# Transformer layer with softmax attention and a four-bit quantized gated feed-forward

A Trainium2 kernel in raw Bass, and a series of changes to it. Each change is traced through the code, then its result is given.

The kernel runs in blocks: weight preparation, normalization with query and value products, attention, and a feed-forward over 64 row tiles. In the attention block, 16 batches of four quads of heads are processed, and the tensor engine computes key scores for quad `i` while it computes max scores for quad `i + 2`. The vector engine reduces each max score from one of three `max_bank` banks into `neg_max`, and the sync engine carries the result through DRAM back into `q_stack`. The scalar engine takes exponentials and saves `pv`, and one PSUM bank, `misc`, serves the row turns, the output turns and the projection in a fixed sequence. Counting semaphores order everything: `m_ready` and `m_used` for the max banks, `misc_ready` and `misc_used` for `misc`.

## The inputs

The reference program's inputs, by name, type and shape:

~~~text
L0_attn_x: float32 [16, 512, 256]
L0_attn_w_att_val: float32 [16, 16, 16]
L0_attn_wv_w: float32 [256, 256]
L0_attn_wv_b: float32 [256]
L0_attn_out_w: float32 [256, 256]
L0_attn_out_b: float32 [256]
L0_ffn_w_gate: float32 [704, 256]
L0_ffn_w_up: float32 [704, 256]
L0_ffn_w_down: float32 [256, 704]
~~~

## The kernel

This version passes the check below. Parts that the changes do not touch are left out, as marked.

~~~python
import concourse.bass as bass
from concourse import mybir
from contextlib import ExitStack
F32 = mybir.dt.float32
F32R = mybir.dt.float32r
U32 = mybir.dt.uint32
I32 = mybir.dt.int32
ALU = mybir.AluOpType
ACT = mybir.ActivationFunctionType
AX = mybir.AxisListType
P = 128
B, T, E = 16, 512, 256
H, D = 16, 16
I = 704
TT = T // P
TILES = B * TT
HALVES = E // P
HH = H // HALVES
QUAD = 4
QUADS = H // QUAD
BLK = 16
VW = 32
KM = 96
KS = KM + 2
FK = [(k * P, min(P, I - k * P)) for k in range((I + P - 1) // P)]
CH = I // 2
EXPONENT = 0x7F800000
ROUND_ADD = (22 << 23) + (1 << 22)
ROUND_MIN = (127 << 23) + ROUND_ADD
SHIFT_MIN = 2.0 ** 22 + 2
TIE_DOWN = 1.0 - 2.0 ** -22
SCALE_MIN = 1e-12
EPS = 1e-5
def spread(ap, n):
    return ap.unsqueeze(2).broadcast_to([ap.shape[0], ap.shape[1], n])
def blocks(ap):
    return ap.rearrange("p (k n) -> p k n", n=BLK)
# ... lines 38 to 74 left out
def build(nc, x, w_att, wv_w, wv_b, out_w, out_b, w_gate, w_up, w_down, out):
    def dram(name, shape, dt):
        return nc.dram_tensor(name, shape, dt, kind="Internal").ap()
# ... lines 78 to 82 left out
    with whole:
        def sb(name, shape, dt=F32, ctx=whole):
            return ctx.enter_context(nc.sbuf_tensor(name, shape, dt))
# ... lines 86 to 110 left out
def weights_block(nc, ctx, x, w_att, wv_w, wv_b, out_w, out_b, w_gate, w_up, w_down,
                  x_all, ident, minus_half, eps, gate_up_T, down_T, out_T, out_bias,
                  qw_high, qw_low, vw_high, vw_low, v_bias):
    def sb(name, shape, dt=F32):
        return ctx.enter_context(nc.sbuf_tensor(name, shape, dt))
    def sem(name):
        return ctx.enter_context(nc.semaphore(name))
    NGU = 2 * I // P
    SPLIT, REST = I // P, I % P
# ... lines 120 to 130 left out
    bank = [ctx.enter_context(nc.psum_tensor(f"turn{k}", [P, 512], F32)) for k in range(8)]
# ... lines 132 to 144 left out
    VALUE_TURNS = HALVES * HALVES
# ... lines 146 to 153 left out
        def _(sp):
            sp.dma_start(vw[:, :, :], wv_w.rearrange("(n p) e -> p n e", p=P)).then_inc(vw_loaded, 16)
            sp.dma_start(ow[:, :, :], out_w.rearrange("(n p) e -> p n e", p=P)).then_inc(ow_loaded, 16)
            sp.dma_start(gu[:, 0:SPLIT, :], w_gate[0:SPLIT * P, :].rearrange("(r p) e -> p r e", p=P))\
              .then_inc(gu_loaded, 16)
            sp.dma_start(gu[0:REST, SPLIT, :], w_gate[SPLIT * P:I, :]).then_inc(gu_loaded, 16)
            sp.dma_start(gu[REST:P, SPLIT, :], w_up[0:P - REST, :]).then_inc(gu_loaded, 16)
            sp.dma_start(gu[:, SPLIT + 1:NGU, :], w_up[P - REST:I, :].rearrange("(r p) e -> p r e", p=P))\
              .then_inc(gu_loaded, 16)
            sp.dma_start(dn[:, :, :], w_down.rearrange("(n p) k -> p n k", p=P)).then_inc(dn_loaded, 16)
            sp.dma_start(v_bias[:, :], wv_b.partition_broadcast(P)).then_inc(bias_loaded, 16)
            sp.dma_start(out_bias[:, :], out_b.partition_broadcast(P)).then_inc(bias_loaded, 16)
            for n in range(4):
                part = B // 4
                sp.dma_start(x_all[:, n * part * TT:(n + 1) * part * TT, :],
                             x[n * part:(n + 1) * part].rearrange("b (s p) e -> p (b s) e", p=P))\
                  .then_inc(x_loaded, 16)
            sp.wait_ge(bias_loaded, 32)
            sp.wait_ge(x_loaded, 64)
        @block.gpsimd
        def _(pool):
            pool.memset(ident[:, :], 0.0).then_inc(consts, 1)
            pool.memset(qw[:, :, :], 0.0).then_inc(qw_zero, 1)
            pool.wait_ge(consts, 1)
            pool.affine_select(out=ident[:, :], in_=ident[:, :], compare_op=ALU.not_equal, fill=1.0,
                               base=0, pattern=[[-1, P]], channel_multiplier=1).then_inc(ident_made, 1)
            pool.memset(minus_half[:, :], -0.5)
            pool.memset(eps[:, :], EPS)
            pool.wait_ge(vw_loaded, 16)
            for n in range(HALVES):
                pool.tensor_copy(vw_dh[:, n, :].rearrange("p (a d h) -> p a d h", d=D, h=HH),
                                 vw[:, n, :].rearrange("p (a h d) -> p a d h", d=D, h=HH)).then_inc(vw_ordered, 1)
        @block.scalar
        def _(act):
            act.wait_ge(qw_zero, 1)
            for h in range(H):
                a, k = h // HH, h % HH
                act.dma_start(qw[k:P:HH, a, k * D:(k + 1) * D], w_att[h]).then_inc(qw_loaded, 16)
            for n, (src, dst, _, _) in enumerate(turns):
                act.wait_ge(turned, n + 1)
                rows = dst.shape[0]
                act.activation(dst, bank[n % 8][0:rows, 0:P], ACT.Copy).then_inc(moved, 1)
        @block.tensor
        def _(pe):
            pe.wait_ge(ident_made, 1)
            for n, (src, dst, steps, other) in enumerate(turns):
                if other is not None:
                    pe.wait_ge(*other)
                if steps:
                    pe.wait_ge(fp4_step, steps)
                if n >= 8:
                    pe.wait_ge(moved, n - 7)
                rows = dst.shape[0]
                pe.transpose(bank[n % 8][0:rows, 0:P], src, ident[:, :]).then_inc(turned, 1)
        @block.vector
        def _(dve):
            dve.wait_ge(gu_loaded, 64)
            flat = gu[:, :, :].rearrange("p r e -> p (r e)")
            done = fp4_quantize(dve, flat, flat, gu_work[:, :, :].rearrange("p r e -> p (r e)"),
                                gu_mag[:, :, :].rearrange("p r e -> p (r e)"),
                                scale[:, :], inverse[:, :], fp4_step, 0)
            dve.wait_ge(dn_loaded, 16)
            flat = dn[:, :, :].rearrange("p r e -> p (r e)")
            n = HALVES * I
            fp4_quantize(dve, flat, flat, gu_work[:, :, :].rearrange("p r e -> p (r e)")[:, 0:n],
                         gu_mag[:, :, :].rearrange("p r e -> p (r e)")[:, 0:n],
                         scale[:, 0:n // BLK], inverse[:, 0:n // BLK], fp4_step, done)
            dve.wait_ge(qw_loaded, 16 * H)
            turned_cols = [qw[:, a, :].rearrange("p (h e) -> p e h", e=D) for a in range(HALVES)]
            cols = [[t[:, a, :].rearrange("p (e h) -> p e h", h=HH) for t in (qw_high, qw_low)]
                    for a in range(HALVES)]
            for a in range(HALVES):
                dve.tensor_copy(cols[a][0], turned_cols[a]).then_inc(split_high, 1)
            dve.wait_ge(moved, VALUE_TURNS)
            dve.tensor_copy(vw_high[:, :, :], vw_T[:, :, :]).then_inc(split_high, 1)
            for a in range(HALVES):
                dve.wait_ge(split_high, a + 1)
                dve.tensor_tensor(cols[a][1], turned_cols[a], cols[a][0].bitcast(F32),
                                  ALU.subtract).then_inc(split_done, 1)
            dve.wait_ge(split_high, HALVES + 1)
            dve.tensor_tensor(vw_low[:, :, :], vw_T[:, :, :], vw_high[:, :, :].bitcast(F32),
                              ALU.subtract).then_inc(split_done, 1)
def prepare_block(nc, ctx, x_all, ident, minus_half, eps, x_split, q_split, values,
                  qw_high, qw_low, vw_high, vw_low, v_bias):
    def sb(name, shape, dt=F32):
        return ctx.enter_context(nc.sbuf_tensor(name, shape, dt))
    def sem(name):
        return ctx.enter_context(nc.semaphore(name))
# ... lines 242 to 250 left out
    turn_bank = [[ctx.enter_context(nc.psum_tensor(f"xt{u}{a}", [P, T], F32)) for a in range(HALVES)]
                 for u in range(2)]
    q_bank = [ctx.enter_context(nc.psum_tensor(f"qb{a}", [P, T], F32)) for a in range(HALVES)]
    v_bank = [ctx.enter_context(nc.psum_tensor(f"vb{a}", [P, E], F32)) for a in range(2)]
# ... lines 255 to 262 left out
    ROUNDS = (-3, (1, B // 2 - 2), B)
# ... lines 264 to 269 left out
        def _(pool):
            def body(n, u):
                m, w = n + 3, 1 - u
                if exists(m):
                    pool.wait_ge(mv_done, TT * m + TT)
                    wait(pool, xn_done, TT * (m - 1))
                    pool.tensor_tensor(rstd[w][:, :], mean_var[w][:, :, 1], eps[:, :], ALU.add)\
                        .then_inc(rstd_base, 1)
                    pool.wait_ge(rstd_base, m + 1)
                    pool.tensor_tensor(rstd[w][:, :], rstd[w][:, :], minus_half[:, :], ALU.pow)\
                        .then_inc(rstd_done, 1)
            rounds(pool, body, *ROUNDS)
# ... lines 282 to 336 left out
        def _(act):
            def body(n, u):
                if exists(n + 1):
                    wait(act, x_stored[1 - u], stored(n - 1, 1 - u, 2) if not isinstance(n, int) or n >= 1 else 0)
                    for a in range(HALVES):
                        act.wait_ge(x_turned, HALVES * (n + 1) + a + 1)
                        act.activation(xh[1 - u][:, a, :], turn_bank[1 - u][a][:, :], ACT.Copy).then_inc(xh_done, 1)
                if exists(n):
                    wait(act, q_stored[u], stored(n - 2, u, 2) if not isinstance(n, int) or n >= 2 else 0)
                    for a in range(HALVES):
                        act.wait_ge(q_made, HALVES * n + a + 1)
                        act.activation(qh[u][:, a, :], q_bank[a][:, :], ACT.Copy, scale=D ** -0.5)\
                           .then_inc(qh_done, 1)
            rounds(act, body, *ROUNDS)
        @block.tensor
        def _(pe):
            def turn(n, u):
                wait(pe, xl_done, HALVES * (n - 1))
                for a in range(HALVES):
                    for s in range(TT):
                        if a == 0:
                            pe.wait_ge(xn_done, TT * n + s + 1)
                        t = pe.transpose(turn_bank[u][a][:, s * P:(s + 1) * P],
                                         xn[u][:, s, a * P:(a + 1) * P], ident[:, :])
                    t.then_inc(x_turned, 1)
            def products(n, u):
                for a in range(HALVES):
                    pe.wait_ge(xl_done, HALVES * n + a + 1)
                    wait(pe, ql_done, HALVES * (n - 1) + a + 1)
                    terms = [(qw_low, xl), (qw_low, xh), (qw_high, xl), (qw_high, xh)]
                    for k, (w, xs) in enumerate(terms):
                        m = pe.matmul(q_bank[a][:, :], w[:, a, :], xs[u][:, a, :],
                                      start=(k == 0), stop=(k == len(terms) - 1))
                    m.then_inc(q_made, 1)
                for s in range(TT):
                    wait(pe, v_done, TT * n + s - 1)
                    terms = [(xs, w, a) for xs, w in ((xl, vw_low), (xl, vw_high), (xh, vw_low), (xh, vw_high))
                             for a in range(HALVES)]
                    for k, (xs, w, a) in enumerate(terms):
                        m = pe.matmul(v_bank[s % 2][:, :], xs[u][:, a, s * P:(s + 1) * P], w[:, a, :],
                                      start=(k == 0), stop=(k == len(terms) - 1))
                    m.then_inc(v_made, 1)
            def body(n, u):
                if exists(n + 1):
                    turn(n + 1, 1 - u)
                if exists(n):
                    products(n, u)
            rounds(pe, body, *ROUNDS)
        @block.sync
        def _(sp):
            def rows(t, n, hl):
                return t[bass.ds(n, 1), :, hl].rearrange("o a d h t -> (d h) (o a) t")
            def body(n, u):
                if exists(n + 1):
                    m, w = n + 1, 1 - u
                    sp.wait_ge(xl_done, HALVES * m + HALVES)
                    sp.dma_start(rows(x_split, m, 0), xh[w][:, :, :].bitcast(F32)).then_inc(x_stored[w], 16)
                    sp.dma_start(rows(x_split, m, 1), xl[w][:, :, :].bitcast(F32)).then_inc(x_stored[w], 16)
                if exists(n):
                    sp.wait_ge(ql_done, HALVES * n + HALVES)
                    sp.dma_start(rows(q_split, n, 0), qh[u][:, :, :].bitcast(F32)).then_inc(q_stored[u], 16)
                    sp.dma_start(rows(q_split, n, 1), ql[u][:, :, :].bitcast(F32)).then_inc(q_stored[u], 16)
                    sp.wait_ge(v_done, TT * n + TT)
                    sp.dma_start(values[bass.ds(n, 1)].rearrange("o s p c -> p (o s) c"), v[u][:, :, :])\
                      .then_inc(v_stored[u], 16)
            rounds(sp, body, *ROUNDS)
            for u in range(2):
                sp.wait_ge(x_stored[u], 32 * (B // 2))
                sp.wait_ge(q_stored[u], 32 * (B // 2))
                sp.wait_ge(v_stored[u], 16 * (B // 2))
def attention_block(nc, ctx, x_all, ident, out_T, out_bias, x_split, q_split, values, max_rows):
    def sb(name, shape, dt=F32):
        return ctx.enter_context(nc.sbuf_tensor(name, shape, dt))
    def pb(name, shape):
        return ctx.enter_context(nc.psum_tensor(name, shape, F32))
    def sem(name):
        return ctx.enter_context(nc.semaphore(name))
    q_stack = [sb(f"q_stack{g}", [P, QUAD, T], F32R) for g in range(QUADS)]
    x_stack = [sb(f"x_stack{g}", [P, QUAD, T], F32R) for g in range(QUADS)]
    v_dense = [sb(f"v_dense{g}", [P, TT, QUAD * D]) for g in range(QUADS)]
    v = [sb(f"v_quad{g}", [P, TT, QUAD, VW]) for g in range(QUADS)]
    probs = [sb(f"probs{j}", [P, QUAD, T]) for j in range(TT)]
    pv_rows = [sb(f"pv_rows{u}", [P, T]) for u in range(2)]
    o_rows = sb("o_rows", [P, TT, E])
    o_T = [sb(f"o_T{a}", [P, T]) for a in range(HALVES)]
    neg_max = [sb(f"neg_max{u}", [P, QUAD * TT]) for u in range(2)]
    max_cols = [sb(f"max_cols{u}", [P, 2 * QUAD * TT]) for u in range(2)]
    max_turned = [sb(f"max_turned{u}", [P, 2 * QUAD * TT]) for u in range(2)]
    recip = sb("recip", [P, TT, QUAD])
    scores = [pb(f"scores{k}", [P, T]) for k in range(3)]
    max_bank = [pb(f"max_bank{k}", [P, T]) for k in range(3)]
    pv = pb("pv", [P, T])
    misc = pb("misc", [P, T])
    stack_loaded = [sem(f"stack_loaded{g}") for g in range(QUADS)]
    max_loaded = [sem(f"max_loaded{g}") for g in range(QUADS)]
    v_loaded = [sem(f"v_loaded{g}") for g in range(QUADS)]
    STACK = 6 * 16
    zeros_set, ones_set, v_spread = sem("zeros_set"), sem("ones_set"), sem("v_spread")
    bias_added, max_stored = sem("bias_added"), sem("max_stored")
    m_ready, m_used, m_split, m_low, m_turned = (
        sem(n) for n in ("m_ready", "m_used", "m_split", "m_low", "m_turned"))
    s_ready, p_ready, pv_done, pv_saved = (
        sem(n) for n in ("s_ready", "p_ready", "pv_done", "pv_saved"))
    misc_ready, misc_used, recip_done = sem("misc_ready"), sem("misc_used"), sem("recip_done")
    LAST = B * QUADS - 1
    PRODUCTS = QUADS * QUAD * TT
    BANK = [0, 1, 2] * (PRODUCTS // 3 - 1) + [0, 1, 2, 1]
    assert len(BANK) == PRODUCTS
    def bank_of(g, k):
        at = QUAD * TT * g + k
        return BANK[at], next(d for d in range(1, PRODUCTS) if BANK[(at - d) % PRODUCTS] == BANK[at])
    def use(kind, b):
        if isinstance(b, int) and b == 0:
            return {"rows0": 0, "rows1": 1, "rows2": 2}[kind]
        if isinstance(b, int) and b == B:
            order = ("rows3", "turn0", "turn1", "proj0", "proj1")
        else:
            order = ("rows3", "turn0", "turn1", "proj0", "rows0", "proj1", "rows1", "rows2")
        return 8 * b - 5 + order.index(kind)
    IN_STEP = {(0, 2): "rows3", (0, 3): "turn0", (1, 0): "turn1", (1, 1): "proj0",
               (1, 2): "rows0", (2, 0): "proj1", (2, 2): "rows1", (3, 2): "rows2"}
    def stands(kind, first):
        return kind is not None and not (first and kind in ("rows3", "turn0", "turn1", "proj0", "proj1"))
    with nc.Block() as block:
        @block.gpsimd
        def _(pool):
            for g in range(QUADS):
                pool.memset(x_stack[g][96:KS, :, :].bitcast(F32), 1.0).then_inc(ones_set, 1)
            pool.wait_ge(ones_set, QUADS)
            for g in range(QUADS):
                pool.memset(v[g][:, :, :, D:VW], 0.0).then_inc(ones_set, 1)
            pool.wait_ge(ones_set, 2 * QUADS)
            for g in range(QUADS):
                pool.memset(v[g][:, :, :, D:D + 1], 1.0).then_inc(ones_set, 1)
            pool.wait_ge(ones_set, 3 * QUADS)
            def quad(b, g, first):
                i = QUADS * b + g
                pool.wait_ge(v_loaded[g], 16 * (b + 1))
                if not first:
                    pool.wait_ge(pv_done, TT * (i - QUADS) + TT)
                at = x_all[:, bass.ds(i, 1), :].rearrange("p o e -> p (o e)")
                pool.tensor_tensor(at, at, out_bias[:, :], ALU.add).then_inc(bias_added, 1)
                pool.tensor_copy(v[g][:, :, :, 0:D], v_dense[g][:, :, :].rearrange("p s (h d) -> p s h d", d=D))\
                    .then_inc(v_spread, 1)
            for g in range(QUADS):
                quad(0, g, True)
            with pool.Fori(1, B) as b:
                for g in range(QUADS):
                    quad(b, g, False)
        @block.sync
        def _(sp):
            def load_stacks(b, g):
                a, h0 = g * QUAD // HH, g * QUAD % HH
                for k in range(4):
                    src = q_split[bass.ds(b, 1), a, k // 2, :, h0:h0 + QUAD, :]
                    sp.dma_start(q_stack[g][D * k:D * k + D, :, :].bitcast(F32), src.rearrange("o d h t -> (o d) h t"))\
                      .then_inc(stack_loaded[g], 16)
                for k in range(2):
                    src = x_split[bass.ds(b, 1), a, :, :, h0:h0 + QUAD, :]
                    sp.dma_start(x_stack[g][2 * D * k:2 * D * k + 2 * D, :, :].bitcast(F32),
                                 src.rearrange("o l d h t -> (o l d) h t")).then_inc(stack_loaded[g], 16)
            def load_values(b, g):
                src = values[bass.ds(b, 1), :, :, g * QUAD * D:(g + 1) * QUAD * D]
                sp.dma_start(v_dense[g][:, :, :], src.rearrange("o s p c -> p (o s) c")).then_inc(v_loaded[g], 16)
            def load_maxima(i, b, g):
                sp.wait_ge(m_turned, i + 1)
                for r in range(TT):
                    sp.dma_start(max_rows[bass.ds(i, 1), :, r, :].rearrange("o c t -> (o c) t"),
                                 max_turned[g % 2][32 * r:32 * r + 32, :]).then_inc(max_stored, 16)
                sp.wait_ge(max_stored, 16 * TT * (i + 1))
                sp.dma_start(q_stack[g][96:KS, :, :].bitcast(F32),
                             max_rows[bass.ds(i, 1)].rearrange("o (l h s) r t -> (o l) h (s r t)", l=2, h=QUAD))\
                  .then_inc(max_loaded[g], 16)
            def quad(b, g, last):
                i = QUADS * b + g
                if not last:
                    sp.wait_ge(s_ready, QUAD * TT * (i + 1))
                    load_stacks(b + 1, g)
                if not (last and g >= 2):
                    load_maxima(i + 2, b + (g + 2) // QUADS, (g + 2) % QUADS)
                if not last:
                    sp.wait_ge(v_spread, i + 1)
                    load_values(b + 1, g)
            for g in range(QUADS):
                load_stacks(0, g)
                load_values(0, g)
            load_maxima(0, 0, 0)
            load_maxima(1, 0, 1)
            with sp.Fori(0, B - 1) as b:
                for g in range(QUADS):
                    quad(b, g, False)
            for g in range(QUADS):
                quad(B - 1, g, True)
        @block.tensor
        def _(pe):
            def max_scores(i, b, g, h, tiles, start):
                if h == 0 and tiles[0] == 0:
                    pe.wait_ge(stack_loaded[g], STACK * (b + 1))
                for s in tiles:
                    bank, back = bank_of(g, TT * h + s)
                    if not (start and TT * h + s < 3):
                        pe.wait_ge(m_used, QUAD * TT * i + TT * h + s - back + 1)
                    pe.matmul(max_bank[bank][:, :], q_stack[g][0:KM, h, s * P:(s + 1) * P],
                              x_stack[g][0:KM, h, :], start=True, stop=True).then_inc(m_ready, 1)
            def key_scores(i, g, j, h, start):
                bank, back = bank_of(g, QUAD * j + h)
                if not (start and j == 0 and h < 3):
                    pe.wait_ge(p_ready, QUAD * (TT * i + j) + h - back + 1)
                pe.matmul(scores[bank][:, :], x_stack[g][0:KS, h, j * P:(j + 1) * P],
                          q_stack[g][0:KS, h, :], start=True, stop=True).then_inc(s_ready, 1)
            def weigh_values(i, b, g, j, start):
                pe.wait_ge(p_ready, QUAD * (TT * i + j + 1))
                if j == 0:
                    pe.wait_ge(v_spread, i + 1)
                    if not start:
                        pe.wait_ge(pv_saved, i)
                for h in range(QUAD):
                    m = pe.matmul(pv[VW * h:VW * h + VW, :], v[g][:, j, h, :], probs[j][:, h, :],
                                  start=(j == 0), stop=(j == TT - 1))
                m.then_inc(pv_done, 1)
            def other(half, kind, b):
                k = use(kind, b)
                if half == 0 and not (isinstance(k, int) and k == 0):
                    pe.wait_ge(misc_used, k)
                if kind[:4] == "rows":
                    g = int(kind[4])
                    if half == 0:
                        pe.wait_ge(pv_saved, QUADS * (b - (g == 3)) + g + 1)
                    for s in range(2 * half, 2 * half + 2):
                        m = pe.transpose(misc[:, s * P:(s + 1) * P], pv_rows[g % 2][:, s * P:(s + 1) * P],
                                         ident[:, :])
                elif kind[:4] == "turn":
                    a = int(kind[4])
                    for s in range(2 * half, 2 * half + 2):
                        m = pe.transpose(misc[:, s * P:(s + 1) * P], o_rows[:, s, a * P:(a + 1) * P],
                                         ident[:, :])
                else:
                    t = 2 * int(kind[4]) + half
                    for a in range(HALVES):
                        m = pe.matmul(misc[:, half * E:(half + 1) * E], o_T[a][:, t * P:(t + 1) * P],
                                      out_T[:, a, :], start=(a == 0), stop=(a == HALVES - 1))
                if half == 1:
                    m.then_inc(misc_ready, 1)
            def quad(b, g, first, last):
                i = QUADS * b + g
                start = first and g == 0
                ahead = not (last and g >= 2)
                ab, ag = b + (g + 2) // QUADS, (g + 2) % QUADS
                for j in range(TT):
                    kind = IN_STEP.get((g, j))
                    if j == 0:
                        pe.wait_ge(max_loaded[g], 16 * (b + 1))
                    for h in range(QUAD):
                        if h % 2 == 0 and stands(kind, first):
                            other(h // 2, kind, b)
                        key_scores(i, g, j, h, start)
                        if ahead:
                            max_scores(i + 2, ab, ag, j, (h,), False)
                    if j > 0:
                        weigh_values(i, b, g, j - 1, start)
                    elif not start:
                        weigh_values(i - 1, b - (g == 0), (g - 1) % QUADS, TT - 1, False)
            for g in range(2):
                pe.wait_ge(zeros_set, 2 * g + 2)
                for h in range(QUAD):
                    max_scores(g, 0, g, h, range(TT), g == 0)
            pe.wait_ge(zeros_set, 2 * QUADS)
            pe.wait_ge(ones_set, 3 * QUADS)
            for g in range(QUADS):
                quad(0, g, True, False)
            with pe.Fori(1, B - 1) as b:
                for g in range(QUADS):
                    quad(b, g, False, False)
            for g in range(QUADS):
                quad(B - 1, g, False, True)
            weigh_values(LAST, B - 1, QUADS - 1, TT - 1, False)
            for kind in ("rows3", "turn0", "turn1", "proj0", "proj1"):
                for half in range(2):
                    other(half, kind, B)
        @block.scalar
        def _(act):
            def exponentials(i, g, j, start, heads):
                for h in heads:
                    act.wait_ge(s_ready, QUAD * (TT * i + j) + h + 1)
                    if not start and h == 0:
                        act.wait_ge(pv_done, TT * (i - 1) + j + 1)
                    act.activation(probs[j][:, h, :], scores[bank_of(g, QUAD * j + h)[0]][:, :], ACT.Exp).then_inc(p_ready, 1)
            def save(i, g, start):
                act.wait_ge(pv_done, TT * i + TT)
                act.activation(pv_rows[g % 2][:, :], pv[:, :], ACT.Copy).then_inc(pv_saved, 1)
            def turn(kind, b):
                act.wait_ge(misc_ready, use(kind, b) + 1)
                act.activation(o_T[int(kind[4])][:, :], misc[:, :], ACT.Copy).then_inc(misc_used, 1)
            def quad(b, g, first):
                i = QUADS * b + g
                for j in range(TT):
                    exponentials(i, g, j, first and g == 0, (0, 1))
                    kind = IN_STEP.get((g, j))
                    if stands(kind, first) and kind[:4] == "turn":
                        turn(kind, b)
                    exponentials(i, g, j, first and g == 0, (2, 3))
                    if j == 0 and not (first and g == 0):
                        save(i - 1, (g - 1) % QUADS, first)
            for g in range(QUADS):
                quad(0, g, True)
            with act.Fori(1, B) as b:
                for g in range(QUADS):
                    quad(b, g, False)
            save(LAST, QUADS - 1, False)
            turn("turn0", B)
            turn("turn1", B)
        @block.vector
        def _(dve):
            def reduce_max(i, g, h, s):
                dve.wait_ge(m_ready, QUAD * TT * i + TT * h + s + 1)
                dve.tensor_reduce(neg_max[g % 2][:, TT * h + s:TT * h + s + 1], max_bank[bank_of(g, TT * h + s)[0]][:, :],
                                  AX.X, ALU.max, negate=True).then_inc(m_used, 1)
            def max_part(part, i, g, start):
                u, n = g % 2, QUAD * TT
                if part == 0:
                    dve.wait_ge(m_used, n * (i + 1))
                    if not start:
                        dve.wait_ge(m_turned, i - 1)
                    dve.tensor_copy(max_cols[u][:, 0:n].bitcast(F32R), neg_max[u][:, :]).then_inc(m_split, 1)
                elif part == 1:
                    dve.wait_ge(m_split, i + 1)
                    dve.tensor_tensor(max_cols[u][:, n:2 * n].bitcast(F32R), neg_max[u][:, :],
                                      max_cols[u][:, 0:n], ALU.subtract).then_inc(m_low, 1)
                else:
                    dve.wait_ge(m_low, i + 1)
                    if not start:
                        dve.wait_ge(max_stored, 16 * TT * (i - 1))
                    dve.transpose(max_turned[u][:, :], max_cols[u][:, :]).then_inc(m_turned, 1)
            def other(part, kind, b):
                k = use(kind, b)
                if kind[:4] == "rows":
                    g = int(kind[4])
                    rows = misc[:, :].rearrange("p (s h c) -> p s h c", h=QUAD, c=VW)
                    if part == 0:
                        dve.wait_ge(misc_ready, k + 1)
                        dve.reciprocal(recip[:, :, :], rows[:, :, :, D]).then_inc(recip_done, 1)
                    else:
                        dve.wait_ge(recip_done, QUADS * (b - (g == 3)) + g + 1)
                        dst = o_rows[:, :, g * QUAD * D:(g + 1) * QUAD * D]\
                            .rearrange("p s (h d) -> p s h d", d=D)
                        dve.tensor_tensor(dst, rows[:, :, :, 0:D],
                                          recip[:, :, :].unsqueeze(3).broadcast_to([P, TT, QUAD, D]),
                                          ALU.mult).then_inc(misc_used, 1)
                elif part == 0:
                    dve.wait_ge(misc_ready, k + 1)
                    dve.wait_ge(bias_added, TT * b)
                    at = x_all[:, bass.ds(TT * (b - 1) + 2 * int(kind[4]), 2), :]
                    dve.tensor_tensor(at, misc[:, :].rearrange("p (s e) -> p s e", e=E), at, ALU.add)\
                       .then_inc(misc_used, 1)
            def quad(b, g, first, last):
                i = QUADS * b + g
                ahead = not (last and g >= 2)
                turning = not (last and g == 3)
                for j in range(TT):
                    kind = IN_STEP.get((g, j))
                    for s in range(TT):
                        if ahead:
                            reduce_max(i + 2, (g + 2) % QUADS, j, s)
                        if j == 0 and s < 3 and turning:
                            max_part(s, i + 1, (g + 1) % QUADS, first and g == 0)
                        if s < 2 and stands(kind, first) and kind[:4] != "turn":
                            other(s, kind, b)
            for g in range(QUADS):
                for t in (q_stack[g], x_stack[g]):
                    dve.memset(t[64:96, :, :].bitcast(F32), 0.0).then_inc(zeros_set, 1)
            for g in range(2):
                for h in range(QUAD):
                    for s in range(TT):
                        reduce_max(g, g, h, s)
                if g == 0:
                    for part in range(3):
                        max_part(part, g, g, True)
            for g in range(QUADS):
                quad(0, g, True, False)
            with dve.Fori(1, B - 1) as b:
                for g in range(QUADS):
                    quad(b, g, False, False)
            for g in range(QUADS):
                quad(B - 1, g, False, True)
            for kind in ("rows3", "proj0", "proj1"):
                for part in range(2):
                    other(part, kind, B)
def ffn_block(nc, ctx, x_all, ident, minus_half, eps, gate_up_T, down_T, out):
    def sb(name, shape, dt=F32):
        return ctx.enter_context(nc.sbuf_tensor(name, shape, dt))
    def pb(name, shape):
        return ctx.enter_context(nc.psum_tensor(name, shape, F32))
    def sem(name):
        return ctx.enter_context(nc.semaphore(name))
    def pair(name, shape, dt=F32):
        return [sb(f"{name}{u}", shape, dt) for u in range(2)]
    stats, mean_var, rstd = pair("f_stats", [P, 6]), pair("f_mean_var", [P, 2]), pair("f_rstd", [P, 1])
    xn, xq, x_T = pair("f_xn", [P, E]), pair("f_xq", [P, E]), pair("f_x_T", [P, HALVES, P])
    x_units, x_mag, x_level = pair("x_units", [P, E]), pair("x_mag", [P, E]), pair("x_level", [P, E])
    x_scale, x_inverse = pair("x_scale", [P, E // BLK]), pair("x_inverse", [P, E // BLK])
    gate = pair("gate", [P, 2, CH])
    h, hq, h_T = pair("h", [P, I]), pair("hq", [P, I]), pair("h_T", [P, len(FK), P])
    h_units, h_mag, h_level = pair("h_units", [P, I]), pair("h_mag", [P, I]), pair("h_level", [P, I])
    h_scale, h_inverse = pair("h_scale", [P, I // BLK]), pair("h_inverse", [P, I // BLK])
    gu_bank = [pb(f"gu_bank{c}", [P, CH]) for c in range(4)]
    x_bank = pb("x_bank", [P, HALVES, P])
    h_bank = [pb(f"h_bank{k}", [P, 4, P]) for k in range(2)]
    y_bank = pb("y_bank", [P, E])
    f_bn, f_mv, f_base, f_rstd, f_xn = (sem(n) for n in ("f_bn", "f_mv", "f_base", "f_rstd", "f_xn"))
    x_step, x_mag_done, x_quantized = sem("x_step"), sem("x_mag_done"), sem("x_quantized")
    h_step, h_mag_done, h_quantized = sem("h_step"), sem("h_mag_done"), sem("h_quantized")
    x_turned, x_moved, gu_made, gate_done, h_made, h_turned, h_moved, y_made, y_added = (
        sem(n) for n in ("f_x_turned", "f_x_moved", "gu_made", "gate_done", "h_made", "h_turned",
                         "h_moved", "y_made", "y_added"))
    stored = sem("y_stored")
    S = 6
    ROUNDS = (-4, (1, TILES // 2 - 2), TILES + 2)
    def exists(n):
        return not isinstance(n, int) or 0 <= n < TILES
    with nc.Block() as block:
        @block.gpsimd
        def _(pool):
            def deviation(n, u):
                pool.wait_ge(f_mv, n + 1)
                wait(pool, f_xn, n - 1)
                pool.tensor_tensor(rstd[u][:, :], mean_var[u][:, 1:2], eps[:, 0:1], ALU.add)\
                    .then_inc(f_base, 1)
                pool.wait_ge(f_base, n + 1)
                pool.tensor_tensor(rstd[u][:, :], rstd[u][:, :], minus_half[:, 0:1], ALU.pow)\
                    .then_inc(f_rstd, 1)
            def scale_back(n, level, scale, out, step, freed, freed_by, done):
                pool.wait_ge(step, S * (n + 1))
                wait(pool, freed, freed_by)
                pool.tensor_tensor(blocks(out), blocks(level), spread(scale, BLK), ALU.mult).then_inc(done, 1)
            def body(n, u):
                if exists(n):
                    scale_back(n, h_level[u][:, :], h_scale[u][:, :], hq[u][:, :], h_step,
                               h_turned, 2 * (n - 1), h_quantized)
                if exists(n + 3):
                    scale_back(n + 3, x_level[1 - u][:, :], x_scale[1 - u][:, :], xq[1 - u][:, :], x_step,
                               x_turned, n + 2, x_quantized)
                if exists(n + 4):
                    deviation(n + 4, u)
            rounds(pool, body, *ROUNDS)
        @block.vector
        def _(dve):
            def amax(n, src, scale, step, freed):
                wait(dve, freed, n - 1)
                dve.tensor_reduce(scale, blocks(src), AX.X, ALU.max, apply_absolute_value=True)\
                   .then_inc(step, 1)
            def scale_of(n, scale, step):
                dve.wait_ge(step, S * n + 1)
                dve.tensor_scalar(scale, scale, 1.0 / 6.0, SCALE_MIN, ALU.mult, ALU.max).then_inc(step, 1)
            def invert(n, scale, inverse, step):
                dve.wait_ge(step, S * n + 2)
                dve.reciprocal(inverse, scale).then_inc(step, 1)
            def in_units(n, src, inverse, units, step):
                dve.wait_ge(step, S * n + 3)
                dve.scalar_tensor_tensor(out=blocks(units), in0=blocks(src), scalar=TIE_DOWN,
                                         in1=spread(inverse, BLK), op0=ALU.mult, op1=ALU.mult)\
                   .then_inc(step, 1)
            def shift(n, mag, units, level, step, mag_done):
                dve.wait_ge(mag_done, n + 1)
                dve.scalar_tensor_tensor(out=level, in0=mag, scalar=SHIFT_MIN, in1=units,
                                         op0=ALU.max, op1=ALU.subtract).then_inc(step, 1)
# ... lines 802 to 864 left out
        def _(act):
            def magnitude(n, units, mag, step, done):
                act.wait_ge(step, S * n + 4)
                act.activation(mag, units, ACT.Abs, scale=2.0 ** 22).then_inc(done, 1)
            def body(n, u):
                if exists(n + 2):
                    act.wait_ge(x_turned, n + 3)
                    act.activation(x_T[u][:, :, :], x_bank[:, :, :], ACT.Copy).then_inc(x_moved, 1)
                if exists(n + 1):
                    for k in range(2):
                        act.wait_ge(gu_made, 4 * (n + 1) + k + 1)
                        if k == 0:
                            wait(act, h_made, 2 * n)
                        act.activation(gate[1 - u][:, k, :], gu_bank[k][:, :], ACT.Silu).then_inc(gate_done, 1)
                if exists(n):
                    magnitude(n, h_units[u][:, :], h_mag[u][:, :], h_step, h_mag_done)
                if exists(n + 3):
                    magnitude(n + 3, x_units[1 - u][:, :], x_mag[1 - u][:, :], x_step, x_mag_done)
                if exists(n - 1):
                    for k in range(2):
                        act.wait_ge(h_turned, 2 * (n - 1) + k + 1)
                        slices = FK[4 * k:4 * k + 4]
                        full = sum(w == P for _, w in slices)
                        a = act.activation(h_T[1 - u][:, 4 * k:4 * k + full, :], h_bank[k][:, 0:full, :],
                                           ACT.Copy)
                        a.then_inc(h_moved, 1)
                        if full < len(slices):
                            w = slices[-1][1]
                            act.activation(h_T[1 - u][0:w, 4 * k + full, :], h_bank[k][0:w, full, :],
                                           ACT.Copy).then_inc(h_moved, 1)
            rounds(act, body, *ROUNDS)
        MOVES = 3
# ... lines 897 to 941 left out
        def _(sp):
            rows = out.rearrange("b (s p) e -> p (b s) e", p=P)
            with sp.Fori(0, TILES) as n:
                sp.wait_ge(y_added, n + 1)
                sp.dma_start(rows[:, bass.ds(n, 1), :], x_all[:, bass.ds(n, 1), :]).then_inc(stored, 16)
            sp.wait_ge(stored, 16 * TILES)
_INS = ['L0_attn_x', 'L0_attn_w_att_val', 'L0_attn_wv_w', 'L0_attn_wv_b', 'L0_attn_out_w', 'L0_attn_out_b',
        'L0_ffn_w_gate', 'L0_ffn_w_up', 'L0_ffn_w_down']
_OUTS = [((16, 512, 256), 'float32')]
def kernel(**inputs):
# ... lines 952 to 957 left out
    for name in _INS:
        a = _np.ascontiguousarray(inputs[name])
        arrays[f"in_{name}_dram"] = a
        args.append(nc.dram_tensor(f"in_{name}_dram", a.shape, _mybir.dt.from_np(a.dtype), kind="ExternalInput").ap())
    for i, (shape, dtype) in enumerate(_OUTS):
        dt = _mybir.dt.from_np(_np.dtype(dtype))
        args.append(nc.dram_tensor(f"out_{i}_dram", shape, dt, kind="ExternalOutput").ap())
# ... lines 965 to 969 left out
~~~

## The check

Each version is built for the chip and then run in the instruction-level simulator with its race detector on. The run must end, and the outputs must be finite and agree with the reference within bounds. A version can fail by a data race (a PSUM bank conflict among them), a semaphore race, a deadlock, NaN or inf, wrong values, a read of memory that it has not written, or a refusal by the build. The simulator fills memory that was never written with NaN and refuses most reads of bytes that still belong to an earlier tile.

## Change 1, to the kernel above

~~~diff
--- before.py
+++ after.py
@@ -560,14 +560,13 @@
                     pe.wait_ge(misc_used, k)
                 if kind[:4] == "rows":
                     g = int(kind[4])
-                    if half == 0:
-                        pe.wait_ge(pv_saved, QUADS * (b - (g == 3)) + g + 1)
-                    for s in range(2 * half, 2 * half + 2):
+                    pe.wait_ge(pv_saved, QUADS * (b - (g == 3)) + g + 1)
+                    for s in range(TT):
                         m = pe.transpose(misc[:, s * P:(s + 1) * P], pv_rows[g % 2][:, s * P:(s + 1) * P],
                                          ident[:, :])
                 elif kind[:4] == "turn":
                     a = int(kind[4])
-                    for s in range(2 * half, 2 * half + 2):
+                    for s in range(TT):
                         m = pe.transpose(misc[:, s * P:(s + 1) * P], o_rows[:, s, a * P:(a + 1) * P],
                                          ident[:, :])
                 else:
~~~

In the tensor engine's `other`, each half of a "rows" or "turn" kind now transposes all `TT` column blocks into `misc`, and the "rows" kind waits on `pv_saved` in both halves. Two things are to be checked: whether the second half's transposes leave in `misc` the values its readers expect at `misc_ready`, and whether `pv_rows[g % 2]` and `o_rows` stay unchanged until those transposes have read them.

Half 0 writes blocks 0 to 3 of `misc`, and half 1 writes the same four from the same source. The uses "rows2", "rows3" and "turn0" already lay transposes over the same columns one after another, so a transpose replaces what it finds. `m.then_inc(misc_ready, 1)` sits under `if half == 1:` on the last transpose, and readers wait for `k + 1` or `use(kind, b) + 1`. They find four complete blocks.

`save` fills all of `pv_rows[g % 2]` in one activation before `pv_saved` reaches `i + 1`; half 1 waits for a count already reached. Apart from the closing "rows3", which no later `save` follows, these transposes run in quad `i + 1`, step 2. The next `save` into that buffer waits for the last `pv_done` of quad `i + 2`, issued in quad `i + 3`, and the Trainium skill's "TensorE: Matmul & The Clock Gate" page states that matmuls complete in program order.

For `o_rows`, "turn0" waits for `misc_used` at 8b - 4, past "rows3" at use 8b - 5 and the earlier rows. "rows0" rewrites `o_rows` only after its own `misc_ready`, which the tensor engine issues after "turn1". Both sources stay unchanged.

Verdict: it passes the check.

Result: the version passed the check.

## Change 2, to the kernel above

~~~diff
--- before.py
+++ after.py
@@ -649,7 +649,7 @@
         def _(dve):
             def reduce_max(i, g, h, s):
                 dve.wait_ge(m_ready, QUAD * TT * i + TT * h + s + 1)
-                dve.tensor_reduce(neg_max[g % 2][:, TT * h + s:TT * h + s + 1], max_bank[bank_of(g, TT * h + s)[0]][:, :],
+                dve.tensor_reduce(neg_max[g % 2][:, TT * h + s:TT * h + s + 1], max_bank[s % 2][:, :],
                                   AX.X, ALU.max, negate=True).then_inc(m_used, 1)
             def max_part(part, i, g, start):
                 u, n = g % 2, QUAD * TT
@@ -696,7 +696,7 @@
                     kind = IN_STEP.get((g, j))
                     for s in range(TT):
                         if ahead:
-                            reduce_max(i + 2, (g + 2) % QUADS, j, s)
+                            reduce_max(i + 2, g, j, s)
                         if j == 0 and s < 3 and turning:
                             max_part(s, i + 1, (g + 1) % QUADS, first and g == 0)
                         if s < 2 and stands(kind, first) and kind[:4] != "turn":
~~~

`reduce_max` now picks its bank as `max_bank[s % 2]` instead of through `bank_of`, and the vector engine's `quad` passes it `g` in place of `(g + 2) % QUADS`. Two things are to be checked: whether `max_bank[s % 2]` is the bank that `max_scores` wrote for the product awaited on `m_ready`, and whether `neg_max[g % 2]` is the buffer that `max_part` reads for quad `i + 2`.

`BANK` begins 0, 1, 2, 0. Before the loop the tensor engine calls `max_scores(g, 0, g, h, range(TT), g == 0)`, so products 0 to 3 of head 0 go to banks 0, 1, 2 and 0. The first three skip their wait through `if not (start and TT * h + s < 3):`. Product 3 has `back` = 3 and waits for `m_used` at 3 - 3 + 1 = 1, which covers only the reduction of product 0.

The vector engine's third reduction, `s` = 2, waits for `m_ready` at 3 and reads `max_bank[s % 2]`, which is `max_bank[0]`; product 2 lies in `max_bank[2]`. Once `m_used` is 1, product 3 may write `max_bank[0]` while that reduction reads it. `m_ready` at 3 does not cover product 3 either, so the two accesses to one bank have no order: a data race, and the value reduced is not product 2's.

For the second place, `g` and `(g + 2) % QUADS` have equal parity, and `reduce_max` now uses `g` only in `neg_max[g % 2]`. That buffer is right; the race stands before `quad` is first called.

Verdict: it fails with a data race.

Result: the version failed with a data race.

~~~text
PsumBankConflict: PSUM bank conflict (core 0): PE WRITE(max_bank0) and the earlier DVE READ(max_bank0) both use PSUM bank 3, partitions 0-31, and nothing orders them: the earlier instruction is DVE instruction #355 and engine PE is only synchronized with DVE instructions through #353. Two engines may not access one 2048-byte PSUM bank within the same 32-partition quadrant at the same time, reads included and whether or not their bytes overlap (here partitions 0-127 on DVE and 0-127 on PE): the bank is one single-ported RAM per partition and the hardware does not arbitrate. On trn2 the NEFF runs to completion and NRT reports TRAINIUM_NC_ERROR_TYPE_PSUM_COLLISION (NRT_EXEC_COMPLETED_WITH_ERR, code 1004), a colliding read can return corrupted data and a colliding Activation or DVE write is mostly dropped; measured for every pairing of a PE write, an Activation read or write and a DVE read or write in one block, clean across quadrants and across banks. Order the two with a semaphore wait, or put them on different banks. (neuron-cc's scheduler fences such pairs, in a pass concourse does not run; Tile serializes the accesses to each PSUM bank.)
[cut]
~~~

## Change 3, to the kernel above

~~~diff
--- before.py
+++ after.py
@@ -454,7 +454,7 @@
             order = ("rows3", "turn0", "turn1", "proj0", "rows0", "proj1", "rows1", "rows2")
         return 8 * b - 5 + order.index(kind)
     IN_STEP = {(0, 2): "rows3", (0, 3): "turn0", (1, 0): "turn1", (1, 1): "proj0",
-               (1, 2): "rows0", (2, 0): "proj1", (2, 2): "rows1", (3, 2): "rows2"}
+               (1, 2): "rows0", (1, 3): "proj1", (2, 2): "rows1", (3, 2): "rows2"}
     def stands(kind, first):
         return kind is not None and not (first and kind in ("rows3", "turn0", "turn1", "proj0", "proj1"))
     with nc.Block() as block:
~~~

In `IN_STEP`, the "proj1" use of `misc` moves from step `(2, 0)` to step `(1, 3)`, directly after "rows0". Two things are to be checked: whether the order of uses in `IN_STEP` still matches the counts that `use` gives for `misc_used` and `misc_ready`, and whether at step `(1, 3)` the waits on `misc_used`, `misc_ready`, `m_ready` and `m_used` form no cycle between the tensor and vector engines.

For b from 1 to 15, `use` numbers "rows3", "turn0", "turn1", "proj0", "rows0", "proj1", "rows1", "rows2" from 8b - 5 to 8b + 2. `IN_STEP` now places them at (0, 2), (0, 3), (1, 0), (1, 1), (1, 2), (1, 3), (2, 2), (3, 2), the same order. At b = 0 `stands` drops "proj1" on both engines, leaving uses 0, 1 and 2.

At (1, 3) half 0 waits for `misc_used` at 8b, the release of "rows0". The vector engine gives it in step (1, 2) after reducing product 9, and there needs only products 8 and 9, its own `recip_done` and the `misc_ready` that the tensor engine issued in that step.

Products 12 to 15 here have `back` 3, 3, 3 and 2, so they wait for reductions 9, 10, 11 and 13. Reductions 9 to 11 lie in the vector engine's step (1, 2). It then reduces 12 and waits for the `misc_ready` of "proj1", issued at `h` = 2 after products 12 and 13. Reduction 13 follows and frees product 15 at `h` = 3. `bias_added` at `TT * b` was already awaited by "proj0". No circle closes.

Verdict: it passes the check.

Result: the version passed the check.
